# A change to a kernel

A Trainium2 kernel in raw Bass. Each change is traced through the code before it is run; then its result is given, and at the end why.

## The inputs

From the reference program:

~~~python
kernel_name = 'mk_cond_resid_d2_seqx_r2_6278c0'
_drawn_inputs = setup_inputs
def setup_inputs(seed: int=0):
    np.random.seed(seed)
    _w = jnp.asarray
    def _rec_inputs():
        import jax
        import jax.numpy as jnp
        _rk = jax.random.key(seed)
        x = -7.109e-05 + 0.9999 * jax.random.normal(jax.random.fold_in(_rk, 1), (32, 128, 2048), jnp.float32)
        _lenS = 128 - jax.random.randint(jax.random.fold_in(_rk, 7), (32,), 0, max(1, 128 // 4) + 1, jnp.int32)
        _lenS2 = 128 - jax.random.randint(jax.random.fold_in(_rk, 8), (32,), 0, max(1, 128 // 4) + 1, jnp.int32)
        itok_B_0_15 = jax.random.randint(jax.random.fold_in(_rk, 11), (32,), 0, 16, jnp.int32)
        itok_B_3_7 = jax.random.randint(jax.random.fold_in(_rk, 12), (32,), 3, 8, jnp.int32)
        return (x, itok_B_0_15, itok_B_3_7)
    x, itok_B_0_15, itok_B_3_7 = _rec_inputs()
    def _L0_cond_setup():
        import jax, jax.numpy as jnp
        import numpy as np
        B, C, T = (64, 128, 2048)
        S, D = (16, 128)
        key = jax.random.key(seed)
        k1, k2, k3 = jax.random.split(key, 3)
        x = jax.random.normal(k1, (B, C, T), dtype=jnp.float32)
        condition = jax.random.randint(k2, (B,), 0, S, dtype=jnp.int64)
        bound = float(np.sqrt(6.0 / C))
        weights = jax.random.uniform(k3, (S, C, D), dtype=jnp.float32, minval=-bound, maxval=bound)
        return {'x': x, 'condition': condition, 'weights': weights}
    _L0_cond_all = _L0_cond_setup()
    _L0_cond_in = {k: v for k, v in _L0_cond_all.items() if k in ('weights',)}
    del _L0_cond_all
    def _L1_cond_setup():
        import jax, jax.numpy as jnp
        import numpy as np
        MAX_LORAS, OUT, IN = (8, 2048, 2048)
        B, S = (4, 1024)
        key = jax.random.key(seed)
        k1, k2, k3 = jax.random.split(key, 3)
        x = jax.random.normal(k1, (B, S, IN), dtype=jnp.float32)
        weight = jax.random.normal(k2, (MAX_LORAS, OUT, IN), dtype=jnp.float32) * 0.02
        adapter_ids = jax.random.randint(k3, (B,), 0, MAX_LORAS, dtype=jnp.int32)
        return {'x': x, 'weight': weight, 'adapter_ids': adapter_ids}
    _L1_cond_all = _L1_cond_setup()
    _L1_cond_in = {k: v for k, v in _L1_cond_all.items() if k in ('weight',)}
    del _L1_cond_all
    return {'x': x, 'itok_B_0_15': itok_B_0_15, 'itok_B_3_7': itok_B_3_7, 'L0_cond_weights': _L0_cond_in['weights'], 'L1_cond_weight': _L1_cond_in['weight']}
def setup_inputs(seed=0):
    import zlib
    import numpy as np
    out = dict(_drawn_inputs(seed))
    spreads = {}
    factors = {}
    for name, (base, spread) in spreads.items():
        noise = np.random.default_rng([zlib.crc32(name.encode()), seed]).standard_normal(out[name].shape)
        drawn = base * np.exp(spread * noise) if base else spread * noise
        out[name] = jnp.asarray(drawn.astype(out[name].dtype))
    for name, factor in factors.items():
        out[name] = (out[name] * factor).astype(out[name].dtype)
    return out
~~~

## The kernel

This version passes the check below.

~~~python
from contextlib import ExitStack
import concourse.bass as bass
from concourse import mybir
F32 = mybir.dt.float32
F32R = mybir.dt.float32r
I32 = mybir.dt.int32
ALU = mybir.AluOpType
COPY = mybir.ActivationFunctionType.Copy
AX_X = mybir.AxisListType.X
ds = bass.ds
P = 128
B = 32
T = 2048
NC = 512
CHUNKS = T // NC
STEPS = CHUNKS * B
KB = T // P
SQ = 32
QUAD = P // SQ
PIECES = 4
KP = KB // PIECES
PF = SQ * KP
XF = T // QUAD
OA = NC // SQ
WBUF = KB * NC
HALF = KP * NC // 2
RAMP = 4
AHEAD = 2
UP, DOWN = (0, 1), (2, 3)
XQ = T // PIECES
EXPERTS = 8
MAXQ = 32
DMA = 16
def build(nc, x, cond, adapter, w0, w1, out):
    ctx = ExitStack()
    with ctx:
        def sb(name, shape, dt=F32):
            return ctx.enter_context(nc.sbuf_tensor(name, shape, dt))
        def ps(name, shape):
            return ctx.enter_context(nc.psum_tensor(name, shape, F32))
        def sem(name):
            return ctx.enter_context(nc.semaphore(name))
        w_high = sb("w_high", [P, 2 * WBUF], F32R)
        w_low = sb("w_low", [P, 2 * WBUF], F32R)
        w_nat = [sb(f"w_nat{s}", [P, OA * PF]) for s in range(2)]
        w_turn = [sb(f"w_turn{s}", [P, KP * NC]) for s in range(2)]
        x_nat = sb("x_nat", [P, QUAD * XF])
        x_turn = sb("x_turn", [P, KB * P])
        x_high = [sb(f"x_high{s}", [P, KB * P], F32R) for s in range(2)]
        x_low = [sb(f"x_low{s}", [P, KB * P], F32R) for s in range(2)]
        z_raw = sb("z_raw", [P, NC])
        z_high = sb("z_high", [P, NC], F32R)
        z_low = sb("z_low", [P, NC], F32R)
        a_full = [sb(f"a_full{s}", [P, P]) for s in range(2)]
        a_high = sb("a_high", [P, P], F32R)
        a_low = sb("a_low", [P, P], F32R)
        out_sb = [sb(f"out_sb{s}", [P, NC]) for s in range(2)]
        ident = sb("ident", [P, P])
        chunk_seq, counting, key_row, not_before, at_step, own, before, before_group, hot = (
            x_turn[:, i * P:(i + 1) * P] for i in range(9))
        by_group = hot[:, 0:2 * MAXQ]
        grid = x_turn[:, 9 * P:9 * P + EXPERTS * B].rearrange("p (e b) -> p e b", b=B)
        has = x_turn[:, 11 * P:11 * P + EXPERTS * B].rearrange("p (e b) -> p e b", b=B)
        small = x_turn[:, 13 * P:15 * P]
        counts, score, expert_no = (small[:, i * EXPERTS:(i + 1) * EXPERTS] for i in range(3))
        from_last, other, place, in_first, order = (small[:, 32 + i * B:32 + (i + 1) * B] for i in range(5))
        lead = small[0:1, 32 + 5 * B:32 + 5 * B + 8]
        part_i = sb("part_i", [P, 1], I32)
        seq_i = sb("seq_i", [P, 1], I32)
        quad_i = sb("quad_i", [P, 1], I32)
        ids_row = sb("ids_row", [P, B], I32)
        cond_i = sb("cond_i", [P, 1], I32)
        expert_i = sb("expert_i", [P, 1], I32)
        best_i = sb("best_i", [P, 1], I32)
        first_e = sb("first_e", [P, 1], I32)
        cols = sb("cols", [P, 16])
        COLS = ["seq", "cond", "result", "group", "first_row", "first_eye", "one",
                "quad", "key", "group_key", "rank", "start", "first", "row", "next_group", "expert"]
        def col(first, last=None):
            return cols[:, COLS.index(first):COLS.index(last or first) + 1]
        SEQ, COND, RESULT, GROUP = range(4)
        step_tab = sb("step_tab", [4, STEPS + 2], I32)
        buffer_tab = sb("buffer_tab", [4, STEPS + 2], I32)
        ROW, EYE, FIRST = range(3)
        group_tab = sb("group_tab", [3, 2 * MAXQ + 2], I32)
        first_row_tab = sb("first_row_tab", [1, 1], I32)
        first_seq_tab = sb("first_seq_tab", [1, 8], I32)
        z_ps = [ps(f"z_ps{s}", [P, NC]) for s in range(RAMP)]
        out_ps = ps("out_ps", [P, NC])
        group_ps, group_tab_ps, step_ps = z_ps[1][:, 0:1], z_ps[1][0:3, P:P + 2 * MAXQ], z_ps[0][0:4, 0:STEPS]
        ids_loaded = sem("ids_loaded")
        own_loaded = sem("own_loaded")
        consts_made = sem("consts_made")
        sort_step = sem("sort_step")
        sort_mm = sem("sort_mm")
        first_known = sem("first_known")
        tables_made = sem("tables_made")
        w_loaded = [sem(f"w_loaded{s}") for s in range(2)]
        w_diag = sem("w_diag")
        w_half_turned = sem("w_half_turned")
        w_turned = sem("w_turned")
        w_rounded = sem("w_rounded")
        w_ready = sem("w_ready")
        xq_loaded = [sem(f"xq_loaded{s}") for s in range(RAMP)]
        xq_turned = sem("xq_turned")
        xq_high_made = sem("xq_high_made")
        xq_split = sem("xq_split")
        x_loaded = sem("x_loaded")
        x_turned = sem("x_turned")
        x_high_made = sem("x_high_made")
        x_split = sem("x_split")
        a_loaded = [sem(f"a_loaded{s}") for s in range(2)]
        a_ready = sem("a_ready")
        a_high_made = sem("a_high_made")
        a_split = sem("a_split")
        gemm_done = sem("gemm_done")
        z_copied = sem("z_copied")
        z_split = sem("z_split")
        out_made = sem("out_made")
        out_copied = sem("out_copied")
        out_stored = [sem(f"out_stored{s}") for s in range(2)]
        ramp_high = [x_high[0][:], x_high[1][:]] + [w_high[:, WBUF + s * T:WBUF + (s + 1) * T] for s in (2, 3)]
        ramp_low = [x_low[0][:], x_low[1][:]] + [w_low[:, WBUF + s * T:WBUF + (s + 1) * T] for s in (2, 3)]
        block = ctx.enter_context(nc.Block())
        def by_step(eng, row, t, most, tab=step_tab):
            return eng.value_load(tab[row:row + 1, ds(t, 1)], min_val=0, max_val=most)
        def of_group(eng, row, q, most, least=0):
            return eng.value_load(group_tab[row:row + 1, ds(q, 1)], min_val=least, max_val=most)
        def count_groups(eng):
            return by_step(eng, GROUP, STEPS - 1, MAXQ - 1) + 1
        def load_sequence(eng, b):
            for j in range(QUAD):
                eng.dma_start(x_nat[j * SQ:(j + 1) * SQ, :].rearrange("p (a f) -> p a f", a=QUAD),
                              x[ds(b, 1), :, j * XF:(j + 1) * XF].rearrange("o (a p) f -> p (o a) f", p=SQ))\
                    .then_inc(x_loaded, DMA)
        rows = w1.rearrange("e o i -> (e o) i")
        def first_row(eng):
            return eng.value_load(first_row_tab[:], min_val=0, max_val=rows.shape[0] - NC)
        def first_seq(eng, s):
            return eng.value_load(first_seq_tab[:, s:s + 1], min_val=0, max_val=B - 1)
        def load_piece(eng, m, row, quads):
            chunk = rows[ds(row, NC), :].rearrange("(a p) i -> p a i", p=SQ)
            for j in quads:
                i0 = j * XF + m * PF
                eng.dma_start(w_nat[m % 2][j * SQ:(j + 1) * SQ, :].rearrange("p (a f) -> p a f", f=PF),
                              chunk[:, :, i0:i0 + PF]).then_inc(w_loaded[m % 2], DMA)
        def load_x_quarter(eng, m, s, b, quads):
            for j in quads:
                i0 = j * XF + m * PF
                eng.dma_start(x_nat[j * SQ:(j + 1) * SQ, s * XQ:(s + 1) * XQ].rearrange("p (a f) -> p a f", a=QUAD),
                              x[ds(b, 1), :, i0:i0 + PF].rearrange("o (a p) f -> p (o a) f", p=SQ))\
                    .then_inc(xq_loaded[s], DMA)
        @block.sync
        def _(sp):
            sp.dma_start(ids_row[:], adapter.partition_broadcast(P)).then_inc(ids_loaded, DMA)
            sp.dma_start(cond_i[:], bass.AP(cond.tensor, 0, [[0, CHUNKS], [1, B], [1, 1]])).then_inc(own_loaded, DMA)
            sp.dma_start(expert_i[:], bass.AP(adapter.tensor, 0, [[0, CHUNKS], [1, B], [1, 1]])).then_inc(own_loaded, DMA)
            sp.wait_ge(first_known, 1)
            row0 = first_row(sp)
            load_piece(sp, 0, row0, UP)
            sp.wait_ge(first_known, 2)
            seqs = {}
            for s in (0, 2):
                seqs[s] = first_seq(sp, s)
                load_x_quarter(sp, 0, s, seqs[s], UP + DOWN)
            for m in range(1, PIECES):
                sp.wait_ge(w_turned, m + 1)
                load_piece(sp, m, row0, UP + DOWN)
                for s in (0, 2):
                    sp.wait_ge(xq_turned, (m - 1) * RAMP + s + 1)
                    load_x_quarter(sp, m, s, seqs[s], UP + DOWN)
            sp.wait_ge(tables_made, 2)
            row1 = of_group(sp, ROW, 1, rows.shape[0] - NC)
            for i in range(AHEAD):
                b = by_step(sp, SEQ, RAMP + i, B - 1)
                for m in range(PIECES):
                    if i == 0:
                        sp.wait_ge(xq_turned, (PIECES - 1) * RAMP + m + 1)
                    else:
                        sp.wait_ge(x_turned, 2 * (RAMP + i - 1) + m // 2 + 1)
                    load_x_quarter(sp, m, m, b, UP + DOWN)
                sp.wait_ge(w_turned, PIECES + i + 1)
                load_piece(sp, i, row1, UP + DOWN)
            for m in range(AHEAD, PIECES):
                sp.wait_ge(w_turned, PIECES + m + 1)
                load_piece(sp, m, row1, UP + DOWN)
            with sp.Fori(2, count_groups(sp)) as q:
                row = of_group(sp, ROW, q, rows.shape[0] - NC)
                for m in range(PIECES):
                    sp.wait_ge(w_turned, q * PIECES + m + 1)
                    load_piece(sp, m, row, UP + DOWN)
        @block.gpsimd
        def _(pool):
            pool.sem_inc(x_split, 2 * RAMP)
            nc.gpsimd.iota(grid, [[1, EXPERTS], [0, B]], channel_multiplier=0,
                           allow_small_or_imprecise_dtypes=True).then_inc(consts_made, 1)
            nc.gpsimd.iota(expert_no, [[1, EXPERTS]], channel_multiplier=0,
                           allow_small_or_imprecise_dtypes=True).then_inc(consts_made, 1)
            nc.gpsimd.iota(from_last, [[-1, B]], base=B, channel_multiplier=0,
                           allow_small_or_imprecise_dtypes=True).then_inc(consts_made, 1)
            nc.gpsimd.memset(ident[:], 0.0).then_inc(consts_made, 1)
            nc.gpsimd.iota(chunk_seq.rearrange("p (c b) -> p c b", b=B), [[512, CHUNKS], [1, B]], channel_multiplier=0,
                           allow_small_or_imprecise_dtypes=True).then_inc(consts_made, 1)
            nc.gpsimd.iota(counting, [[1, P]], channel_multiplier=0,
                           allow_small_or_imprecise_dtypes=True).then_inc(consts_made, 1)
            nc.gpsimd.iota(part_i[:], [[0, 1]], channel_multiplier=1).then_inc(consts_made, 1)
            pool.wait_ge(consts_made, 4)
            nc.gpsimd.affine_select(out=ident[:], in_=ident[:], compare_op=ALU.not_equal, fill=1.0, base=0,
                                    pattern=[[-1, P]], channel_multiplier=1).then_inc(consts_made, 1)
            pool.wait_ge(consts_made, CONSTS)
            def x_rest(t, s, halves=(0, 1)):
                for h in halves:
                    half = slice(h * T // 2, (h + 1) * T // 2)
                    pool.wait_ge(x_high_made, t * 2 + (h + 1))
                    nc.gpsimd.tensor_tensor(x_low[s][:, half], x_turn[:, half], x_high[s][:, half], ALU.subtract)\
                        .then_inc(x_split, 1)
            def z_rest(t):
                pool.wait_ge(z_copied, 2 * t + 2)
                nc.gpsimd.tensor_tensor(z_low[:], z_raw[:], z_high[:], ALU.subtract).then_inc(z_split, 1)
            def add_eye(s, loads):
                pool.wait_ge(a_loaded[s], loads * DMA)
                nc.gpsimd.tensor_tensor(a_full[s][:], a_full[s][:], ident[:], ALU.add).then_inc(a_ready, 1)
            def a_rest(t, s):
                pool.wait_ge(a_high_made, t + 1)
                nc.gpsimd.tensor_tensor(a_low[:], a_full[s][:], a_high[:], ALU.subtract).then_inc(a_split, 1)
            for m in range(PIECES):
                for s in range(RAMP):
                    part = slice(m * XQ, (m + 1) * XQ)
                    pool.wait_ge(xq_high_made, m * RAMP + s + 1)
                    nc.gpsimd.tensor_tensor(ramp_low[s][:, part], x_turn[:, s * XQ:(s + 1) * XQ], ramp_high[s][:, part],
                                            ALU.subtract).then_inc(xq_split, 1)
                if m == 0:
                    add_eye(0, 1)
                if m == 1:
                    a_rest(0, 0)
                    add_eye(1, 1)
            z_rest(0)
            x_rest(4, 0, (0,))
            a_rest(1, 1)
            z_rest(1)
            x_rest(4, 0, (1,))
            add_eye(0, 2)
            a_rest(2, 0)
            z_rest(2)
            add_eye(1, 2)
            a_rest(3, 1)
            z_rest(3)
            x_rest(5, 1)
            add_eye(0, 3)
            a_rest(4, 0)
            with pool.Fori(RAMP // 2, STEPS // 2 - 1) as p:
                for s in (1, 0):
                    t = 2 * p + (2 - s)
                    z_rest(t - 1)
                    x_rest(t + 1, 1 - s)
                    add_eye(s, p + (2 - s))
                    a_rest(t, s)
            z_rest(STEPS - 2)
            add_eye(1, STEPS // 2)
            a_rest(STEPS - 1, 1)
        @block.scalar
        def _(act):
            act.sem_inc(out_copied, 1)
            act.sem_inc(x_loaded, (RAMP + AHEAD) * QUAD * DMA)
            act.sem_inc(x_high_made, 2 * RAMP)
            def load_x(t):
                load_sequence(act, by_step(act, SEQ, t, B - 1))
            def load_a(t, s):
                c = by_step(act, COND, t, w0.shape[0] - 1)
                act.dma_start(a_full[s][:], w0[ds(c, 1), :, :].rearrange("o c d -> (o c) d"))\
                    .then_inc(a_loaded[s], DMA)
            def take_x(t, s):
                for h in range(2):
                    half = slice(h * T // 2, (h + 1) * T // 2)
                    act.wait_ge(x_turned, t * 2 + (h + 1))
                    nc.scalar.activation(x_high[s][:, half], x_turn[:, half], COPY).then_inc(x_high_made, 1)
            def take_z(t, s, raw=True):
                act.wait_ge(gemm_done, t + 2)
                if raw:
                    nc.scalar.activation(z_raw[:], z_ps[s][:], COPY).then_inc(z_copied, 1)
                nc.scalar.activation(z_high[:], z_ps[s][:], COPY).then_inc(z_copied, 1)
            def take_out(t, s, stored):
                at = by_step(act, RESULT, t, B * P * T - NC)
                if stored is not None:
                    act.wait_ge(out_stored[s], stored * DMA)
                act.wait_ge(out_made, t + 1)
                nc.scalar.activation(out_sb[s][:], out_ps[:], COPY).then_inc(out_copied, 1)
                act.wait_ge(out_copied, t + 2)
                act.dma_start(bass.AP(out.tensor, at, [[T, P], [1, NC]]), out_sb[s][:]).then_inc(out_stored[s], DMA)
            def take_a(t, s):
                act.wait_ge(a_ready, t + 1)
                nc.scalar.activation(a_high[:], a_full[s][:], COPY).then_inc(a_high_made, 1)
            def beside(t, s, stored, more=True):
                take_z(t - 1, 1 - s)
                if more:
                    take_x(t + 1, 1 - s)
                    load_x(t + 2)
                    act.wait_ge(a_split, t)
                    load_a(t + 1, 1 - s)
                take_out(t - 1, 1 - s, stored)
                take_a(t, s)
            act.wait_ge(consts_made, CONSTS)
            nc.scalar.activation(out_sb[0][:, 0:1], ident[:, 0:1], COPY)
            act.wait_ge(first_known, 1)
            load_piece(act, 0, first_row(act), DOWN)
            act.wait_ge(first_known, 2)
            seqs = {}
            for s in (1, 3):
                seqs[s] = first_seq(act, s)
                load_x_quarter(act, 0, s, seqs[s], DOWN + UP)
            def round_w(m, h):
                if h == 0:
                    act.wait_ge(w_half_turned, m + 1)
                else:
                    act.wait_ge(w_turned, m + 3)
                at = m * KP * NC + h * HALF
                nc.scalar.activation(w_high[:, at:at + HALF], w_turn[m % 2][:, h * HALF:(h + 1) * HALF], COPY)\
                    .then_inc(w_rounded, 1)
            def round_x_quarter(m, s):
                act.wait_ge(xq_turned, m * RAMP + s + 1)
                nc.scalar.activation(ramp_high[s][:, m * XQ:(m + 1) * XQ], x_turn[:, s * XQ:(s + 1) * XQ], COPY)\
                    .then_inc(xq_high_made, 1)
            for m in range(PIECES):
                round_w(m, 0)
                round_x_quarter(m, 0)
                round_w(m, 1)
                for s in range(1, RAMP):
                    round_x_quarter(m, s)
                    if s in seqs and m < PIECES - 1:
                        load_x_quarter(act, m + 1, s, seqs[s], DOWN + UP)
                if m == 0:
                    act.wait_ge(tables_made, 2)
                    load_a(0, 0)
                    load_a(1, 1)
                if m == 1:
                    take_a(0, 0)
                if m == 2:
                    act.wait_ge(a_split, 1)
                    load_a(2, 0)
            take_z(0, 0)
            take_x(4, 0)
            take_out(0, 0, None)
            take_a(1, 1)
            act.wait_ge(out_made, 1)
            take_z(1, 1)
            act.wait_ge(a_split, 2)
            load_a(3, 1)
            take_out(1, 1, None)
            take_a(2, 0)
            act.wait_ge(out_made, 2)
            take_z(2, 2)
            take_x(5, 1)
            load_x(6)
            act.wait_ge(a_split, 3)
            load_a(4, 0)
            take_out(2, 0, 1)
            take_a(3, 1)
            act.wait_ge(out_made, 3)
            take_z(3, 3)
            act.wait_ge(a_split, 4)
            load_a(5, 1)
            take_out(3, 1, 1)
            take_a(4, 0)
            with act.Fori(RAMP // 2, STEPS // 2 - 1) as p:
                beside(2 * p + 1, 1, p)
                beside(2 * p + 2, 0, p)
            beside(STEPS - 1, 1, STEPS // 2 - 1, more=False)
            take_z(STEPS - 1, 1, raw=False)
            take_out(STEPS - 1, 1, STEPS // 2 - 1)
            for s in range(2):
                act.wait_ge(out_stored[s], STEPS // 2 * DMA)
        @block.vector
        def _(dve):
            done = [0]
            def link(instruction):
                done[0] += 1
                instruction.then_inc(sort_step, 1)
                dve.wait_ge(sort_step, done[0])
            dve.sem_inc(w_turned, 2)
            dve.sem_inc(x_turned, 2 * RAMP)
            nc.vector.memset(cols[:], 0.0).then_inc(sort_step, 1)
            nc.vector.memset(step_tab[:], 0).then_inc(sort_step, 1)
            done[0] = 2
            dve.wait_ge(consts_made, CONSTS)
            nc.vector.tensor_scalar(seq_i[:], part_i[:], B - 1, None, ALU.bitwise_and).then_inc(sort_step, 1)
            nc.vector.tensor_scalar(quad_i[:], part_i[:], P - B, None, ALU.bitwise_and).then_inc(sort_step, 1)
            done[0] += 2
            dve.wait_ge(sort_step, done[0])
            nc.vector.tensor_copy(col("seq"), seq_i[:]).then_inc(sort_step, 1)
            nc.vector.tensor_copy(col("quad"), quad_i[:]).then_inc(sort_step, 1)
            nc.vector.tensor_scalar(col("result"), quad_i[:], float(NC // B), None, ALU.mult).then_inc(sort_step, 1)
            nc.vector.memset(col("one"), 1.0).then_inc(sort_step, 1)
            done[0] += 4
            dve.wait_ge(sort_step, done[0])
            link(nc.vector.scalar_tensor_tensor(out=col("result"), in0=col("seq"), scalar=float(P * T),
                                                in1=col("result"), op0=ALU.mult, op1=ALU.add))
            dve.wait_ge(ids_loaded, DMA)
            link(nc.vector.tensor_tensor(has, ids_row[:].unsqueeze(1).to_broadcast([P, EXPERTS, B]), grid, ALU.is_equal))
            link(nc.vector.tensor_reduce(counts, has, AX_X, ALU.add))
            link(nc.vector.scalar_tensor_tensor(out=score, in0=counts, scalar=float(EXPERTS), in1=expert_no,
                                                op0=ALU.mult, op1=ALU.add))
            link(nc.vector.tensor_reduce(best_i[:], score, AX_X, ALU.max))
            link(nc.vector.tensor_scalar(first_e[:], best_i[:], EXPERTS - 1, None, ALU.bitwise_and))
            nc.vector.tensor_scalar(first_row_tab[:], first_e[0:1, :], T.bit_length() - 1, None, ALU.logical_shift_left)\
                .then_inc(first_known, 1)
            link(nc.vector.tensor_tensor(in_first, ids_row[:], first_e[:].to_broadcast([P, B]), ALU.is_equal))
            link(nc.vector.tensor_tensor(order, in_first, from_last, ALU.mult))
            link(nc.vector.max(lead, order[0:1, :]))
            nc.vector.tensor_scalar(first_seq_tab[:], lead, -1.0, float(B), ALU.mult, ALU.add).then_inc(first_known, 1)
            link(nc.vector.tensor_tensor(other, ids_row[:], first_e[:].to_broadcast([P, B]), ALU.not_equal))
            link(nc.vector.scalar_tensor_tensor(out=place, in0=ids_row[:], scalar=1.0, in1=other,
                                                op0=ALU.add, op1=ALU.mult))
            link(nc.vector.scalar_tensor_tensor(
                out=key_row.rearrange("p (c b) -> p c b", b=B),
                in0=place.unsqueeze(1).to_broadcast([P, CHUNKS, B]), scalar=float(B),
                in1=chunk_seq.rearrange("p (c b) -> p c b", b=B), op0=ALU.mult, op1=ALU.add))
            link(nc.vector.tensor_tensor(own, key_row, ident[:], ALU.mult))
            link(nc.vector.reduce_sum(col("key"), own, AX_X))
            nc.vector.tensor_scalar(before, key_row, col("key"), None, ALU.is_lt).then_inc(sort_step, 1)
            nc.vector.tensor_tensor(col("group_key"), col("key"), col("seq"), ALU.subtract).then_inc(sort_step, 1)
            nc.vector.tensor_scalar(not_before, key_row, col("key"), None, ALU.is_ge).then_inc(sort_step, 1)
            done[0] += 3
            dve.wait_ge(sort_step, done[0])
            nc.vector.tensor_scalar(before_group, key_row, col("group_key"), None, ALU.is_lt).then_inc(sort_step, 1)
            nc.vector.reduce_sum(col("rank"), before, AX_X).then_inc(sort_step, 1)
            done[0] += 2
            dve.wait_ge(sort_step, done[0])
            link(nc.vector.reduce_sum(col("start"), before_group, AX_X))
            link(nc.vector.tensor_tensor(col("first"), col("rank"), col("start"), ALU.is_equal))
            assert done[0] == RANKED
            nc.vector.tensor_scalar(at_step, counting, col("rank"), None, ALU.is_equal).then_inc(sort_step, 1)
            dve.wait_ge(own_loaded, 2 * DMA)
            nc.vector.tensor_copy(col("cond"), cond_i[:]).then_inc(sort_step, 1)
            nc.vector.tensor_copy(col("expert"), expert_i[:]).then_inc(sort_step, 1)
            nc.vector.tensor_scalar(col("row"), col("quad"), float(NC // B), None, ALU.mult).then_inc(sort_step, 1)
            nc.vector.tensor_tensor(col("first_eye"), col("quad"), col("first"), ALU.mult).then_inc(sort_step, 1)
            done[0] += 5
            dve.wait_ge(sort_step, done[0])
            link(nc.vector.scalar_tensor_tensor(out=col("row"), in0=col("expert"), scalar=float(T),
                                                in1=col("row"), op0=ALU.mult, op1=ALU.add))
            nc.vector.tensor_tensor(col("first_row"), col("row"), col("first"), ALU.mult).then_inc(sort_step, 1)
            dve.wait_ge(sort_mm, 1)
            nc.vector.tensor_scalar(col("group"), group_ps, -1.0, None, ALU.add).then_inc(sort_step, 1)
            nc.vector.tensor_copy(col("next_group"), group_ps).then_inc(sort_step, 1)
            done[0] += 3
            dve.wait_ge(sort_step, done[0])
            nc.vector.tensor_scalar(by_group[:, 0:MAXQ], counting[:, 0:MAXQ], col("group"), None,
                                    ALU.is_equal).then_inc(sort_step, 1)
            nc.vector.tensor_scalar(by_group[:, MAXQ:], counting[:, 0:MAXQ], col("next_group"), None,
                                    ALU.is_ge).then_inc(sort_step, 1)
            done[0] += 2
            assert done[0] == GROUPED
            dve.wait_ge(sort_mm, 2)
            nc.vector.tensor_copy(group_tab[:, 0:2 * MAXQ], group_tab_ps).then_inc(tables_made, 1)
            dve.wait_ge(sort_mm, 3)
            link(nc.vector.tensor_copy(step_tab[:, 0:STEPS], step_ps))
            nc.vector.tensor_scalar(buffer_tab[:], step_tab[:], 1, WBUF.bit_length() - 1, ALU.bitwise_and,
                                    ALU.logical_shift_left).then_inc(tables_made, 1)
            def add_identity(n, m, eye):
                squares = bass.AP(w_nat[m % 2], m * KP * PF, [[OA * PF, P], [PF + SQ, KP], [1, SQ]])
                one = ident[:, ds(eye, SQ)].unsqueeze(1).to_broadcast([P, KP, SQ])
                nc.vector.tensor_tensor(squares, squares, one, ALU.add).then_inc(w_diag, 1)
                dve.wait_ge(w_diag, n + 1)
            def turn(m, r0, r1):
                nat = w_nat[m % 2][:].rearrange("p (a r c) -> p r a c", r=KP, c=SQ)
                turned = w_turn[m % 2][:].rearrange("p (r a c) -> p r a c", r=KP, c=SQ)
                return nc.vector.transpose(turned[:, r0:r1], nat[:, r0:r1])
            def turn_x_by_quarters(i):
                for m in range(PIECES):
                    dve.wait_ge(xq_loaded[m], (PIECES + i + 1) * (QUAD * DMA))
                    if i == 0:
                        dve.wait_ge(xq_split, (PIECES - 1) * RAMP + m + 1)
                    else:
                        dve.wait_ge(x_split, 2 * (RAMP + i - 1) + m // 2 + 1)
                    part = slice(m * XQ, (m + 1) * XQ)
                    turned = nc.vector.transpose(x_turn[:, part].rearrange("p (k a c) -> p k a c", a=QUAD, c=SQ),
                                                 x_nat[:, part].rearrange("p (a k c) -> p k a c", a=QUAD, c=SQ))
                    if m % 2 == 1:
                        turned.then_inc(x_turned, 1)
            def turn_x(t, ahead):
                dve.wait_ge(x_loaded, t * (QUAD * DMA) + (ahead + 1) * (QUAD * DMA))
                for h in range(2):
                    blocks = slice(h * KB // 2, (h + 1) * KB // 2)
                    dve.wait_ge(x_split, t * 2 + (2 * ahead - 1 + h))
                    nc.vector.transpose(x_turn[:].rearrange("p (k a c) -> p k a c", a=QUAD, c=SQ)[:, blocks],
                                        x_nat[:].rearrange("p (a k c) -> p k a c", a=QUAD, c=SQ)[:, blocks])\
                        .then_inc(x_turned, 1)
            def turn_x_quarter(m, s):
                dve.wait_ge(xq_loaded[s], (m + 1) * (QUAD * DMA))
                if m > 0:
                    dve.wait_ge(xq_split, (m - 1) * RAMP + s + 1)
                part = slice(s * XQ, (s + 1) * XQ)
                nc.vector.transpose(x_turn[:, part].rearrange("p (k a c) -> p k a c", a=QUAD, c=SQ),
                                    x_nat[:, part].rearrange("p (a k c) -> p k a c", a=QUAD, c=SQ)).then_inc(xq_turned, 1)
            def low_half(m, h):
                at = m * KP * NC + h * HALF
                dve.wait_ge(w_rounded, 2 * m + h + 1)
                return nc.vector.tensor_tensor(w_low[:, at:at + HALF], w_turn[m % 2][:, h * HALF:(h + 1) * HALF],
                                               w_high[:, at:at + HALF], ALU.subtract)
            for m in range(PIECES):
                dve.wait_ge(w_loaded[m % 2], (m // 2 + 1) * (QUAD * DMA))
                add_identity(m, m, 0)
                if m >= 2:
                    dve.wait_ge(w_ready, m - 1)
                turn(m, 0, KP // 2).then_inc(w_half_turned, 1)
                turn_x_quarter(m, 0)
                turn(m, KP // 2, KP).then_inc(w_turned, 1)
                low_half(m, 0)
                turn_x_quarter(m, 1)
                low_half(m, 1).then_inc(w_ready, 1)
                turn_x_quarter(m, 2)
                turn_x_quarter(m, 3)
            def prepare(q, buf, eye, m):
                n = q * PIECES + m
                at = buf * WBUF + m * KP * NC
                high = w_high[:, at:at + KP * NC]
                low = w_low[:, at:at + KP * NC]
                dve.wait_ge(w_loaded[m % 2], (q * 2 + m // 2 + 1) * (QUAD * DMA))
                add_identity(n, m, eye)
                dve.wait_ge(w_ready, n - 1)
                turn(m, 0, KP).then_inc(w_turned, 1)
                dve.wait_ge(w_turned, n + 3)
                nc.vector.tensor_copy(high, w_turn[m % 2][:]).then_inc(w_rounded, 1)
                dve.wait_ge(w_rounded, n + PIECES + 1)
                nc.vector.tensor_tensor(low, w_turn[m % 2][:], high, ALU.subtract).then_inc(w_ready, 1)
            def turn_ahead(start, end):
                with dve.If(end > start):
                    with dve.Fori(start, end) as t:
                        turn_x(t, 2)
            def beside_first():
                eye = of_group(dve, EYE, 1, P - SQ)
                end = of_group(dve, FIRST, MAXQ + 1, STEPS - 1, RAMP)
                turn_x_by_quarters(0)
                prepare(1, 1, eye, 0)
                turn_x_by_quarters(1)
                prepare(1, 1, eye, 1)
                with dve.If(end > 4):
                    turn_x(4, 2)
                dve.wait_ge(gemm_done, 4)
                prepare(1, 1, eye, 2)
                with dve.If(end > 5):
                    turn_x(5, 2)
                dve.wait_ge(gemm_done, 5)
                prepare(1, 1, eye, 3)
                turn_ahead(6, end)
            def beside(q, buf):
                eye = of_group(dve, EYE, q + 1, P - SQ)
                start = of_group(dve, FIRST, q + MAXQ, STEPS - 1, RAMP)
                end = of_group(dve, FIRST, q + (MAXQ + 1), STEPS - 1, RAMP)
                dve.wait_ge(gemm_done, start + 1)
                for m in range(PIECES):
                    prepare(q + 1, buf, eye, m)
                    if m == 0:
                        turn_x(start, 2)
                    elif m < PIECES - 1:
                        with dve.If(end > start + m):
                            turn_x(start, m + 2)
                    else:
                        turn_ahead(start + m, end)
            beside_first()
            with dve.Fori(1, count_groups(dve) - 1, 2) as q:
                beside(q, 0)
                beside(q + 1, 1)
            last_start = of_group(dve, FIRST, count_groups(dve) + (MAXQ - 1), STEPS - 1, RAMP)
            turn_ahead(last_start, STEPS - 1)
            dve.wait_ge(z_copied, 2 * STEPS - 1)
            nc.vector.tensor_tensor(z_low[:], z_ps[1][:], z_high[:], ALU.subtract).then_inc(z_split, 1)
        @block.tensor
        def _(pe):
            pe.sem_inc(gemm_done, 1)
            pe.wait_ge(sort_step, RANKED)
            nc.tensor.matmul(group_ps, not_before, col("first"), start=True, stop=True).then_inc(sort_mm, 1)
            pe.wait_ge(sort_step, GROUPED)
            nc.tensor.matmul(group_tab_ps, col("first_row", "one"), by_group, start=True, stop=True).then_inc(sort_mm, 1)
            nc.tensor.matmul(step_ps, col("seq", "group"), at_step, start=True, stop=True).then_inc(sort_mm, 1)
            pe.wait_ge(tables_made, 2)
            def of_step(t):
                return by_step(pe, GROUP, t, MAXQ - 1), by_step(pe, GROUP, t, WBUF, buffer_tab)
            def high_passes(t, s, q, at, first=0, end=KB):
                for k in range(first, end):
                    if k % (KB // 2) == 0:
                        pe.wait_ge(x_high_made, t * 2 + (1 + 2 * k // KB))
                    if k % KP == 0:
                        pe.wait_ge(w_ready, q * PIECES + (k // KP + 1))
                    xs = x_high[s][:, k * P:(k + 1) * P]
                    nc.tensor.matmul(z_ps[s][:], xs, w_high[:, ds(at + k * NC, NC)], start=(k == 0), stop=False)
                    nc.tensor.matmul(z_ps[s][:], xs, w_low[:, ds(at + k * NC, NC)], start=False, stop=False)
            def low_pass(t, s, at):
                for k in range(KB):
                    if k % (KB // 2) == 0:
                        pe.wait_ge(x_split, t * 2 + (1 + 2 * k // KB))
                    xs = x_low[s][:, k * P:(k + 1) * P]
                    last = nc.tensor.matmul(z_ps[s][:], xs, w_high[:, ds(at + k * NC, NC)],
                                            start=False, stop=(k == KB - 1))
                last.then_inc(gemm_done, 1)
            def by_a(t, copies):
                pe.wait_ge(z_copied, copies)
                pe.wait_ge(a_split, t + 1)
                pe.wait_ge(out_copied, t + 1)
                nc.tensor.matmul(out_ps[:], a_high[:], z_high[:], start=True, stop=False)
                nc.tensor.matmul(out_ps[:], a_low[:], z_high[:], start=False, stop=False)
                pe.wait_ge(z_split, t + 1)
                nc.tensor.matmul(out_ps[:], a_high[:], z_low[:], start=False, stop=True).then_inc(out_made, 1)
            def step(t, s):
                q, at = of_step(t)
                high_passes(t, s, q, at)
                by_a(t - 1, t * 2)
                low_pass(t, s, at)
            def ramp_piece(m, s):
                ks = range(m * KP, (m + 1) * KP)
                pe.wait_ge(xq_high_made, m * RAMP + s + 1)
                for k in ks:
                    if k % (KP // 2) == 0:
                        pe.wait_ge(w_rounded, 2 * k // KP + 1)
                    nc.tensor.matmul(z_ps[s][:], ramp_high[s][:, k * P:(k + 1) * P], w_high[:, k * NC:(k + 1) * NC],
                                     start=(k == 0), stop=False)
                pe.wait_ge(xq_split, m * RAMP + s + 1)
                for k in ks:
                    nc.tensor.matmul(z_ps[s][:], ramp_low[s][:, k * P:(k + 1) * P], w_high[:, k * NC:(k + 1) * NC],
                                     start=False, stop=False)
                pe.wait_ge(w_ready, m + 1)
                for k in ks:
                    last = nc.tensor.matmul(z_ps[s][:], ramp_high[s][:, k * P:(k + 1) * P], w_low[:, k * NC:(k + 1) * NC],
                                            start=False, stop=(k == KB - 1))
                return last
            for m in range(PIECES - 1):
                for s in range(RAMP):
                    ramp_piece(m, s)
            for s in range(RAMP):
                if s == RAMP - 1:
                    by_a(0, 2)
                ramp_piece(PIECES - 1, s).then_inc(gemm_done, 1)
            q, at = of_step(RAMP)
            high_passes(RAMP, 0, q, at, 0, KP)
            by_a(1, 4)
            high_passes(RAMP, 0, q, at, KP, 3 * KP)
            by_a(2, 6)
            high_passes(RAMP, 0, q, at, 3 * KP)
            low_pass(RAMP, 0, at)
            by_a(3, 8)
            with nc.Fori(RAMP // 2, STEPS // 2 - 1, engines=(mybir.EngineType.PE,), hint_back_edge=True) as p:
                step(2 * p + 1, 1)
                step(2 * p + 2, 0)
            step(STEPS - 1, 1)
            by_a(STEPS - 1, 2 * STEPS - 1)
CONSTS = 8
RANKED = 29
GROUPED = 40
_INS = ["x", "itok_B_0_15", "itok_B_3_7", "L0_cond_weights", "L1_cond_weight"]
def kernel(**inputs):
    import numpy as np
    import concourse.bacc as bacc
    from concourse.bass_utils import run_bass_kernel_spmd
    nc = bacc.Bacc("TRN2", target_bir_lowering=False, num_devices=1, dynamic_dma_scratch_size=1024)
    arrays, args = {}, []
    for name in _INS:
        a = np.ascontiguousarray(inputs[name])
        arrays[f"in_{name}"] = a
        args.append(nc.dram_tensor(f"in_{name}", a.shape, mybir.dt.from_np(a.dtype), kind="ExternalInput").ap())
    args.append(nc.dram_tensor("out", (B, P, T), F32, kind="ExternalOutput").ap())
    build(nc, *args)
    r = run_bass_kernel_spmd(nc, [arrays], core_ids=[0])
    return r.results[0]["out"]
~~~

## The check

Each version is built for the chip and then run in the instruction-level simulator with its race detector on. The run must end, and the outputs must be finite and agree with the reference within bounds. A version can fail by a data race, a semaphore race, a deadlock, NaN or inf, wrong values, a read of memory that it has not written, or a refusal by the build. The simulator fills memory that was never written with NaN and refuses most reads of bytes that still belong to an earlier tile. The race detector takes semaphore waits and drains, with what follows from them, as order. Queue order serves between TensorE's matmuls and transposes, except in the row-tile case below; on another engine it does not order a compute instruction's write after an earlier compute instruction's read, whatever the distance. It also counts as data races, when nothing orders them, two engines on one PSUM bank and 32-partition quadrant, reads included; two matmuls from different row tiles of one tiling mode into one bank and quadrant; and two Pool instructions in which different Q7 cores both read or both write the same 16 partitions, the cores being counted from each operand's start partition. A wait on an engine's compute instruction covers its earlier compute instructions. Most reads of SBUF or PSUM bytes last written under another tensor's name are refused, padding included.

## Change 1, to the kernel above

~~~diff
--- before.py
+++ after.py
@@ -119,9 +119,18 @@
         out_made = sem("out_made")
         out_copied = sem("out_copied")
         out_stored = [sem(f"out_stored{s}") for s in range(2)]
+        end_copied = [sem(f"end_copied{h}") for h in range(2)]
+        end_stored = [sem(f"end_stored{h}") for h in range(2)]
         ramp_high = [x_high[0][:], x_high[1][:]] + [w_high[:, WBUF + s * T:WBUF + (s + 1) * T] for s in (2, 3)]
         ramp_low = [x_low[0][:], x_low[1][:]] + [w_low[:, WBUF + s * T:WBUF + (s + 1) * T] for s in (2, 3)]
+        END = [slice(h * NC // 2, (h + 1) * NC // 2) for h in range(2)]
+        end_z_ps, end_out_ps = z_ps[2:], z_ps[:2]
         block = ctx.enter_context(nc.Block())
+        def store_end(eng, h, at):
+            eng.wait_ge(end_copied[h], 1)
+            eng.dma_start(bass.AP(out.tensor, at, [[T, P], [1, NC // 2]]), out_sb[1][:, END[h]])\
+                .then_inc(end_stored[h], DMA)
+            eng.wait_ge(end_stored[h], DMA)
         def by_step(eng, row, t, most, tab=step_tab):
             return eng.value_load(tab[row:row + 1, ds(t, 1)], min_val=0, max_val=most)
         def of_group(eng, row, q, most, least=0):
@@ -189,6 +198,7 @@
                 for m in range(PIECES):
                     sp.wait_ge(w_turned, q * PIECES + m + 1)
                     load_piece(sp, m, row, UP + DOWN)
+            store_end(sp, 1, by_step(sp, RESULT, STEPS - 1, B * P * T - NC) + NC // 2)
         @block.gpsimd
         def _(pool):
             pool.sem_inc(x_split, 2 * RAMP)
@@ -365,10 +375,15 @@
                 beside(2 * p + 1, 1, p)
                 beside(2 * p + 2, 0, p)
             beside(STEPS - 1, 1, STEPS // 2 - 1, more=False)
-            take_z(STEPS - 1, 1, raw=False)
-            take_out(STEPS - 1, 1, STEPS // 2 - 1)
-            for s in range(2):
-                act.wait_ge(out_stored[s], STEPS // 2 * DMA)
+            for h in range(2):
+                act.wait_ge(gemm_done, STEPS + 1 + h)
+                nc.scalar.activation(z_high[:, END[h]], end_z_ps[h][:, END[h]], COPY).then_inc(z_copied, 1)
+            at = by_step(act, RESULT, STEPS - 1, B * P * T - NC)
+            act.wait_ge(out_stored[1], (STEPS // 2 - 1) * DMA)
+            act.wait_ge(out_made, STEPS)
+            nc.scalar.activation(out_sb[1][:, END[0]], end_out_ps[0][:, END[0]], COPY).then_inc(end_copied[0], 1)
+            store_end(act, 0, at)
+            act.wait_ge(out_stored[0], STEPS // 2 * DMA)
         @block.vector
         def _(dve):
             done = [0]
@@ -563,8 +578,13 @@
                 beside(q + 1, 1)
             last_start = of_group(dve, FIRST, count_groups(dve) + (MAXQ - 1), STEPS - 1, RAMP)
             turn_ahead(last_start, STEPS - 1)
-            dve.wait_ge(z_copied, 2 * STEPS - 1)
-            nc.vector.tensor_tensor(z_low[:], z_ps[1][:], z_high[:], ALU.subtract).then_inc(z_split, 1)
+            for h in range(2):
+                dve.wait_ge(z_copied, 2 * STEPS - 1 + h)
+                nc.vector.tensor_tensor(z_low[:, END[h]], end_z_ps[h][:, END[h]], z_high[:, END[h]], ALU.subtract)\
+                    .then_inc(z_split, 1)
+            dve.wait_ge(out_stored[1], (STEPS // 2 - 1) * DMA)
+            dve.wait_ge(out_made, STEPS + 1)
+            nc.vector.tensor_copy(out_sb[1][:, END[1]], end_out_ps[1][:, END[1]]).then_inc(end_copied[1], 1)
         @block.tensor
         def _(pe):
             pe.sem_inc(gemm_done, 1)
@@ -641,8 +661,40 @@
             with nc.Fori(RAMP // 2, STEPS // 2 - 1, engines=(mybir.EngineType.PE,), hint_back_edge=True) as p:
                 step(2 * p + 1, 1)
                 step(2 * p + 2, 0)
-            step(STEPS - 1, 1)
-            by_a(STEPS - 1, 2 * STEPS - 1)
+            t = STEPS - 1
+            q, at = of_step(t)
+            for k in range(KB):
+                if k % (KB // 2) == 0:
+                    pe.wait_ge(x_high_made, t * 2 + (1 + 2 * k // KB))
+                if k % KP == 0:
+                    pe.wait_ge(w_ready, q * PIECES + (k // KP + 1))
+                xs = x_high[1][:, k * P:(k + 1) * P]
+                for ws in (w_high, w_low):
+                    for h in range(2):
+                        nc.tensor.matmul(end_z_ps[h][:, END[h]], xs, ws[:, ds(at + (k * NC + h * NC // 2), NC // 2)],
+                                         start=(k == 0 and ws is w_high), stop=False)
+            by_a(t - 1, t * 2)
+            def end_low_pass(h, first, end):
+                for k in range(first, end):
+                    if k % (KB // 2) == 0:
+                        pe.wait_ge(x_split, t * 2 + (1 + 2 * k // KB))
+                    last = nc.tensor.matmul(end_z_ps[h][:, END[h]], x_low[1][:, k * P:(k + 1) * P],
+                                            w_high[:, ds(at + (k * NC + h * NC // 2), NC // 2)],
+                                            start=False, stop=(k == KB - 1))
+                return last
+            def end_by_a(h):
+                pe.wait_ge(a_split, t + 1)
+                pe.wait_ge(z_copied, 2 * t + (1 + h))
+                nc.tensor.matmul(end_out_ps[h][:, END[h]], a_high[:], z_high[:, END[h]], start=True, stop=False)
+                nc.tensor.matmul(end_out_ps[h][:, END[h]], a_low[:], z_high[:, END[h]], start=False, stop=False)
+                pe.wait_ge(z_split, t + (1 + h))
+                nc.tensor.matmul(end_out_ps[h][:, END[h]], a_high[:], z_low[:, END[h]], start=False, stop=True)\
+                    .then_inc(out_made, 1)
+            end_low_pass(0, 0, KB).then_inc(gemm_done, 1)
+            end_low_pass(1, 0, 3 * KP)
+            end_by_a(0)
+            end_low_pass(1, 3 * KP, KB).then_inc(gemm_done, 1)
+            end_by_a(1)
 CONSTS = 8
 RANKED = 29
 GROUPED = 40
~~~

### Trace

1. The diff, hunk by hunk.
 - Setup: four semaphores (`end_copied[0..1]`, `end_stored[0..1]`), column halves `END` (0:256, 256:512), and aliases `end_z_ps` = z_ps[2], z_ps[3] and `end_out_ps` = z_ps[0], z_ps[1]. `store_end` is a new helper.
 - SP: stores half 1 of the last step from `out_sb[1]`.
 - ACT: the last `take_z`/`take_out` become two `z_high` half copies, one `out_sb[1]` half copy, a store and changed final waits.
 - DVE: two `z_low` halves, then a copy of out half 1.
 - PE: step 127 and its `by_a` are unrolled into halves over four banks.

2. Bounds of the setup. STEPS = 4·32 = 128. Each z_ps is [128, 512] fp32, 2 KiB, one bank, so no two of the four aliases share a bank. No SBUF or PSUM is added. About 41 semaphores in all is under the 256 on the core, of which some are reserved.

3. PE high passes at t = 127. Waits: `x_high_made` at k=0 is 255 and at k=8 is 256. Supply: 8 from `sem_inc`, plus two for each t = 4..127, giving 8+248 = 256. `w_ready` keeps the old formula. The column operand `ds(at + (k * NC + h * NC // 2), NC // 2)` at its largest is 8192+7680+256, ending at 16384 = 2·WBUF, in bounds. `start=(k == 0 and ws is w_high)` is true once per h, and each h has its own bank, so neither start clears the other's bits; the w_low matmul at k=0 accumulates.

4. Do the writes to z_ps[2] and z_ps[3] meet older readers? Their last readers are ACT's `take_z(2, 2)` and `take_z(3, 3)`. PE waited `by_a(3, 8)`, z_copied ≥ 8, which covers both copies of step 3. Closed by that wait.

5. `by_a(t - 1, t * 2)` with t=127 waits z_copied ≥ 254. ACT gives two for each t = 0..126, the last pair in `beside(STEPS - 1, ...)` via `take_z(126, 0)`, which waits gemm_done ≥ 128 = 1 + 127 earlier steps. It also waits a_split ≥ 127, out_copied ≥ 127 and z_split ≥ 127, all from step 126 or earlier. out_made becomes 127, which frees `take_out(126)`. No cycle.

6. Low passes and gemm_done. `end_low_pass(0, 0, KB)` waits x_split 255 and 256, supplied by 8+248, and raises gemm_done to 129. `end_low_pass(1, 0, 12)` follows, then `end_by_a(0)`, then k=12..15 raises it to 130. ACT waits STEPS+1+h = 129 and 130. Match. Step k=12 needs no new x_split wait, since k=8 was passed on the same queue.

7. Can the order low1-part, `end_by_a(0)`, low1-rest deadlock? `end_by_a(0)` needs a_split 128, z_copied 255 and z_split 128.
 - z_copied 255 is ACT's h=0 copy, which needs only gemm_done 129, already issued; before it ACT does `take_out(126)` and `take_a(127)`.
 - z_split 128 is 127 from Pool plus DVE's h=0, which needs z_copied 255.
 - a_split 128 is `a_rest(127)`, which needs `take_a(127)`, and that needs a_ready 128 from `add_eye(1, 64)`.
 None waits for gemm_done 130, so the chain is acyclic. `end_by_a(1)` needs 256 and 129, supplied by the h=1 copies after 130.

8. z_high and z_low reuse. ACT overwrites `z_high[:, 0:256]` after gemm_done 129. That increment sits on a matmul after `by_a(126)`, which read z_high and had waited for Pool's z_split 127, so Pool's read is ordered too. DVE's z_low write follows z_copied 255 and inherits this. The h=1 writes touch columns 256:512 while PE reads 0:256 of the same tensors: disjoint bytes. Could DVE's increment satisfy PE's wait for Pool's 127? DVE's increment comes causally after that wait, so no semaphore race there.

9. a_high and a_low. `take_a(127)` rewrites a_high after `take_out(126)` waited out_made 127. `a_rest(127)` waits a_high_made 128, so PE's `by_a(126)` reads of a_low are finished as well. No later writer exists while the two halves use them.

10. Are z_ps[0] and z_ps[1] free as outputs? z_ps[0] held step 126, read twice by ACT up to z_copied 254; PE writes it after z_copied 255. z_ps[1] held step 125, read before 252. The removed `out_copied` wait guarded out_ps, which these matmuls no longer write. `start=True` opens each bank's group, and the three matmuls cover exactly the 256 columns that are later read.

11. Bank conflicts, pair by pair. The Trainium skill on PSUM says two engines on one bank and quadrant collide, reads included.
 - z_ps[2]: PE done at 129, ACT reads, DVE reads only after z_copied 255.
 - z_ps[3]: PE done at 130, ACT, then DVE after 256.
 - z_ps[0]: PE done at out_made 128, then ACT alone.
 - z_ps[1]: PE done at 129, then DVE alone.
 Overlapping pairs, such as DVE on z_ps[2] with PE on z_ps[3] or z_ps[0], or ACT on z_ps[0] with DVE on z_ps[1], use different banks.

12. out_made: 127 after `by_a(126)`, 128 and 129 from the halves. ACT waits STEPS = 128, DVE STEPS+1 = 129. Correct.

13. out_sb[1]. Odd t = 1..125 makes 63 stores, 63·16 = 1008. Both ACT and DVE wait out_stored[1] ≥ (64−1)·16 = 1008 before writing, so the old DMA read and, through it, the old ACT write are ordered. ACT writes 0:256, DVE 256:512, disjoint. Each store on this semaphore was issued only after the preceding one was waited for, so no shared-in-flight ambiguity arises. out_stored[0] gets 64 stores, 1024, and ACT waits exactly that.

14. Stores. `end_copied[0]` is raised by ACT's copy and waited by ACT before its DMA; `end_copied[1]` by DVE's copy and waited by SP. Each `end_stored` carries one DMA and is waited at 16 before the program ends. Offsets: `at` and `at + 256`, rows of 256 elements with pitch T, together the old 512 columns. SP had passed tables_made ≥ 2, so step_tab is written before its load.

15. Legality. DVE subtraction has one PSUM input and one SBUF input starting at partition 0; `tensor_copy` reads PSUM fp32 into SBUF; matmul N is 256 ≤ 512; float32r operands are the same tensors as before. PE names `t`, `at`, `last` resolve in their closures, and nested functions shadow through parameters.

16. Weighing. Every changed count agrees with its supply, all four banks have one user at a time, and the split order has no cycle. The riskiest access is PE's write of z_ps[0] as output, closed by `pe.wait_ge(z_copied, 2 * t + (1 + h))`. The residual doubt is an unseen builder limit. The forecast is that the version passes.

Verdict before the run: it passes the check (chance of passing: 91 in 100).

### Result

The version passed the check. It also gave the right result on a Trainium2 chip.

## Why change 1 passed

A near version failed with a data race:

~~~text
PsumBankConflict: PSUM bank conflict (core 0): DVE READ(z_ps1) and the earlier Activation READ(z_ps1) both use PSUM bank 1, partitions 0-31, and nothing orders them: the earlier instruction is Activation instruction #1565 and engine DVE is only synchronized with Activation instructions through #1564.
Prior Instruction I-1587 : ACT Activation out=[dt.float32r@z_high_set+256:[[512, 128], [1, 256]]] in=[dt.float32@z_ps1_set+256:[[512, 128], [1, 256]], 0, 1, 0] func=ActivationFunctionType.Copy  update:S[z_copied]++1
[cut]
~~~

From that version to this one:

~~~diff
--- before.py
+++ after.py
@@ -125,5 +125,5 @@
         ramp_low = [x_low[0][:], x_low[1][:]] + [w_low[:, WBUF + s * T:WBUF + (s + 1) * T] for s in (2, 3)]
         END = [slice(h * NC // 2, (h + 1) * NC // 2) for h in range(2)]
-        end_ps = [z_ps[2], z_ps[3]]
+        end_z_ps, end_out_ps = z_ps[2:], z_ps[:2]
         block = ctx.enter_context(nc.Block())
         def store_end(eng, h, at):
@@ -376,11 +376,11 @@
                 beside(2 * p + 2, 0, p)
             beside(STEPS - 1, 1, STEPS // 2 - 1, more=False)
-            act.wait_ge(gemm_done, STEPS + 1)
             for h in range(2):
-                nc.scalar.activation(z_high[:, END[h]], z_ps[1][:, END[h]], COPY).then_inc(z_copied, 1)
+                act.wait_ge(gemm_done, STEPS + 1 + h)
+                nc.scalar.activation(z_high[:, END[h]], end_z_ps[h][:, END[h]], COPY).then_inc(z_copied, 1)
             at = by_step(act, RESULT, STEPS - 1, B * P * T - NC)
             act.wait_ge(out_stored[1], (STEPS // 2 - 1) * DMA)
             act.wait_ge(out_made, STEPS)
-            nc.scalar.activation(out_sb[1][:, END[0]], end_ps[0][:, END[0]], COPY).then_inc(end_copied[0], 1)
+            nc.scalar.activation(out_sb[1][:, END[0]], end_out_ps[0][:, END[0]], COPY).then_inc(end_copied[0], 1)
             store_end(act, 0, at)
             act.wait_ge(out_stored[0], STEPS // 2 * DMA)
@@ -581,9 +581,9 @@
             for h in range(2):
                 dve.wait_ge(z_copied, 2 * STEPS - 1 + h)
-                nc.vector.tensor_tensor(z_low[:, END[h]], z_ps[1][:, END[h]], z_high[:, END[h]], ALU.subtract)\
+                nc.vector.tensor_tensor(z_low[:, END[h]], end_z_ps[h][:, END[h]], z_high[:, END[h]], ALU.subtract)\
                     .then_inc(z_split, 1)
             dve.wait_ge(out_stored[1], (STEPS // 2 - 1) * DMA)
             dve.wait_ge(out_made, STEPS + 1)
-            nc.vector.tensor_copy(out_sb[1][:, END[1]], end_ps[1][:, END[1]]).then_inc(end_copied[1], 1)
+            nc.vector.tensor_copy(out_sb[1][:, END[1]], end_out_ps[1][:, END[1]]).then_inc(end_copied[1], 1)
         @block.tensor
         def _(pe):
@@ -662,14 +662,38 @@
                 step(2 * p + 1, 1)
                 step(2 * p + 2, 0)
-            step(STEPS - 1, 1)
-            pe.wait_ge(a_split, STEPS)
-            for h in range(2):
-                pe.wait_ge(z_copied, 2 * STEPS - 1 + h)
-                nc.tensor.matmul(end_ps[h][:, END[h]], a_high[:], z_high[:, END[h]], start=True, stop=False)
-                nc.tensor.matmul(end_ps[h][:, END[h]], a_low[:], z_high[:, END[h]], start=False, stop=False)
-            for h in range(2):
-                pe.wait_ge(z_split, STEPS + h)
-                nc.tensor.matmul(end_ps[h][:, END[h]], a_high[:], z_low[:, END[h]], start=False, stop=True)\
+            t = STEPS - 1
+            q, at = of_step(t)
+            for k in range(KB):
+                if k % (KB // 2) == 0:
+                    pe.wait_ge(x_high_made, t * 2 + (1 + 2 * k // KB))
+                if k % KP == 0:
+                    pe.wait_ge(w_ready, q * PIECES + (k // KP + 1))
+                xs = x_high[1][:, k * P:(k + 1) * P]
+                for ws in (w_high, w_low):
+                    for h in range(2):
+                        nc.tensor.matmul(end_z_ps[h][:, END[h]], xs, ws[:, ds(at + (k * NC + h * NC // 2), NC // 2)],
+                                         start=(k == 0 and ws is w_high), stop=False)
+            by_a(t - 1, t * 2)
+            def end_low_pass(h, first, end):
+                for k in range(first, end):
+                    if k % (KB // 2) == 0:
+                        pe.wait_ge(x_split, t * 2 + (1 + 2 * k // KB))
+                    last = nc.tensor.matmul(end_z_ps[h][:, END[h]], x_low[1][:, k * P:(k + 1) * P],
+                                            w_high[:, ds(at + (k * NC + h * NC // 2), NC // 2)],
+                                            start=False, stop=(k == KB - 1))
+                return last
+            def end_by_a(h):
+                pe.wait_ge(a_split, t + 1)
+                pe.wait_ge(z_copied, 2 * t + (1 + h))
+                nc.tensor.matmul(end_out_ps[h][:, END[h]], a_high[:], z_high[:, END[h]], start=True, stop=False)
+                nc.tensor.matmul(end_out_ps[h][:, END[h]], a_low[:], z_high[:, END[h]], start=False, stop=False)
+                pe.wait_ge(z_split, t + (1 + h))
+                nc.tensor.matmul(end_out_ps[h][:, END[h]], a_high[:], z_low[:, END[h]], start=False, stop=True)\
                     .then_inc(out_made, 1)
+            end_low_pass(0, 0, KB).then_inc(gemm_done, 1)
+            end_low_pass(1, 0, 3 * KP)
+            end_by_a(0)
+            end_low_pass(1, 3 * KP, KB).then_inc(gemm_done, 1)
+            end_by_a(1)
 CONSTS = 8
 RANKED = 29
~~~

The easiest place to break is the end of step 127, where ACT, DVE and PE share the work on its halves. DVE starts half 0 at `dve.wait_ge(z_copied, 2 * STEPS - 1 + h)`, which is 255. Only ACT's first half copy is then known to be finished. In the near version ACT's second copy followed the first with no wait between them, so it may still have been reading.

In the near version both halves were columns of `z_ps[1]`. The message shows ACT's copy of columns 256 onward, which updates `z_copied`, unordered with a DVE read of bank 1. DVE was synchronized only through the instruction before it. The DVE instruction is cut; it can only be the half 0 subtraction, since half 1 waits for 256, which covers that copy. Different columns do not help, because the rule, given by the check, the message and the Trainium skill on PSUM, goes by bank and 32-partition quadrant, reads included.

Here `end_z_ps, end_out_ps = z_ps[2:], z_ps[:2]` gives each half its own bank. ACT on `z_ps[3]` and DVE on `z_ps[2]` cannot collide. The new order keeps them apart as well: ACT's second copy waits for `gemm_done` 130, which PE raises only after `end_by_a(0)` has waited for `z_split` 128, DVE's half 0. The separate banks also let PE write half 1 in `z_ps[3]` while ACT and DVE read half 0 in `z_ps[2]`. DVE reads `z_ps[3]` only at 256, after ACT's copy.

The outputs use `z_ps[0]` and `z_ps[1]`, whose last ACT reads ended by `z_copied` 254 and 252, before PE's waits for 255 and 256. In the kernel before the change, one whole ACT copy preceded 255, so no ACT read remained.

The trace in hindsight. Step 11 decided it: "DVE reads only after z_copied 255" and the bank of each half, listed one by one. Its examples of overlapping pairs leave out the pair of the near failure, ACT on `z_ps[3]` with DVE on `z_ps[2]`, rightly, since here that pair is ordered; its bank entries cover it too. Step 10 closes another bank risk, the reuse of `z_ps[0]` and `z_ps[1]`.

Recounted: 41 semaphores, `x_high_made` 256, `z_copied` 254 before step 127, `gemm_done` 129 and 130, 63 odd stores giving 1008. One clause is wrong, without harm: step 8 has the h=1 writes happen "while PE reads 0:256", but they follow `gemm_done` 130, which PE raises after `end_by_a(0)`, so those reads are over.

The doubt in step 16 about "an unseen builder limit" is settled for this build by the pass. The right result on the chip was reported separately.

To carry over. When a final step is split into column halves so that two engines overlap on them, check that each half lies in its own PSUM bank, since disjoint columns of one bank and quadrant still conflict, reads included.
